# A change to a kernel

A Trainium2 kernel in raw Bass. Each change is traced through the code before it is run; then its result is given, and at the end why.

## The inputs

The reference program's inputs, by name, type and shape:

~~~text
x: float32 [5000, 128]
src: int32 [85000]
dst: int32 [85000]
L0_gnn_W: float32 [128, 128]
L0_gnn_b: float32 [128]
L1_gnn_W_edge: float32 [128, 256]
L1_gnn_W_node: float32 [128, 128]
L1_gnn_b_node: float32 [128]
L2_gnn_W1: float32 [128, 128]
L2_gnn_a_src1: float32 [16, 8]
L2_gnn_a_dst1: float32 [16, 8]
L2_gnn_b1: float32 [128]
L2_gnn_W2: float32 [128, 128]
L2_gnn_a_src2: float32 [16, 8]
L2_gnn_a_dst2: float32 [16, 8]
L2_gnn_b2: float32 [128]
L3_gnn_Wq: float32 [128, 128]
L3_gnn_bq: float32 [128]
L3_gnn_Wk: float32 [128, 128]
L3_gnn_bk: float32 [128]
L3_gnn_Wv: float32 [128, 128]
L3_gnn_bv: float32 [128]
L3_gnn_Wskip: float32 [128, 128]
L3_gnn_bskip: float32 [128]
~~~

## The kernel

This version passes the check below. Parts that the changes do not touch are left out, as marked.

~~~python
from contextlib import ExitStack
import concourse.bass as bass
from concourse import mybir
F32 = mybir.dt.float32
BF16 = mybir.dt.bfloat16
I32 = mybir.dt.int32
ALU = mybir.AluOpType
ACT = mybir.ActivationFunctionType
AX = mybir.AxisListType
P = 128
G = 8
RING = 4
H = 2
SLOTS = 8
# ... lines 15 to 17 left out
SOFTMAX_EPS = 1e-16
class Count:
    def __init__(self, sem, per=1, by=1):
        self.sem, self.per, self.by, self.base = sem, per, by, 0
    def __call__(self, r, k=None):
        return self.sem, (r * self.per + (self.per if k is None else k + 1)) * self.by + self.base
    def close(self, rounds):
        self.base += rounds * self.per * self.by
class Place:
    def __init__(self, i, k, g, n):
        self.i, self.k, self.g, self.n = i, k, g, n
        self.q = k % 2
    def plus(self, d):
        at = self.k + d
# ... lines 32 to 34 left out
def sweep(eng, n, turn, early=0, late=0):
# ... lines 36 to 44 left out
def program(nc, x, src, dst, w0, b0, w_edge, w_node, b_node, w1, as1, ad1, b1, w2, as2, ad2, b2,
            wq, bq, wk, bk, wv, bv, wskip, bskip, out):
    N, D = x.shape
    E = src.shape[0]
    T = -(-E // P)
    NB = -(-N // P)
    NP = NB * P
    STEPS = T + NB - 1
    NG = -(-STEPS // G)
    SC = -(-(NG * G) // P)
    SP_ = SC * P
    FULL, REST = N // P, N % P
    UNITS = NB // H
    HEADS1, HEADS3 = as1.shape[0], 2
    Q_SCALE = float(D // HEADS3) ** -0.5
    DH = D + HEADS1
    PLACES, STRIDE, BANK = 9, 170, 512
# ... lines 62 to 70 left out
    ctx = ExitStack()
    with ctx:
        def sb(name, shape, dt=F32):
            return ctx.enter_context(nc.sbuf_tensor(name, shape, dt))
        def sem(name):
            return ctx.enter_context(nc.semaphore(name))
        X = sb("X", [P, NB, D])
        acc = sb("acc", [P, NB + G, DH])
        nodeQ = sb("nodeQ", [P, NB, D])
        nodeD = sb("nodeD", [P, NB, 3, HEADS1], BF16)
        nodeMS = sb("nodeMS", [P, NB, 2, HEADS1])
        nodeS, nodeM = nodeMS[:, :, 0, :], nodeMS[:, :, 1, :]
# ... lines 83 to 93 left out
        ident = sb("ident", [P, P])
# ... lines 95 to 99 left out
        consts = sb("consts", [P, 4, 1])
        moments = sb("moments", [P, SLOTS, H, 8])
        wbuf = sb("wbuf", [P, 3, 4 * D])
        bias = sb("bias", [P, 8, D])
        srcI = sb("srcI", [P, RING, G], I32)
        O = sb("O", [P, 2, G, P])
        Ob = sb("Ob", [P, RING, G, P], BF16)
        Ot = sb("Ot", [P, RING, G, P], BF16)
        Ot32 = sb("Ot32", [P, 2, G, P])
        V = sb("V", [P, 2, G, DH])
# ... lines 110 to 123 left out
        newM2 = sb("newM2", [P, 2, G, HEADS1], BF16)
        diff = sb("diff", [P, 2, HEADS1])
        resc = sb("resc", [P, 2, HEADS1])
# ... lines 127 to 134 stand in the diff
        def wide(ap, n):
            return ap.unsqueeze(len(ap.shape)).to_broadcast([*ap.shape, n])
        def heads(ap, h):
            return ap.rearrange("p g (h c) -> p g h c", h=h)
# ... lines 139 to 144 left out
        def loaded(eng, which, table, g, n, most, of=None):
# ... lines 146 to 150 left out
        index, staged, onehot, onehot32, turned, onehotT, turned32, toedge, prodded, logit, logitT, segmax, segT, flagged, lastmaxed, \
            lastmax1ed, lastmax2ed, nmax, pens, tmaxed, resets, carried, forward, newMed, newM1ed, newM2ed, drop, rescale, noted, counted, \
            maxedge, belowed, bound, factor, weight, values, emptied, sums, scaled, added = credited = [
                Count(sem(name)) for name in (
# ... lines 155 to 158 left out
        noted.per = G
        ring_rows = [Count(sem(f"rows{r}"), 1, 16 * G) for r in range(RING)]
        ring_hot = [Count(sem(f"hot{r}"), 1, 16) for r in range(RING)]
# ... lines 162 to 179 stand in the diff
        work = nodeQ[:, :, :].rearrange("p b f -> p (b f)")
        vsb = work[:, 0:1024]
        row = [work[0:1, k * 1024:(k + 1) * 1024] for k in range(2, 5)]
        flatA = psA[:, :, :].rearrange("p g w -> p (g w)")
        vall = [psD[:, :, :].rearrange("p a b -> p (a b)")]
        psN = flatA[:, 0:1024].rearrange("p (a e) -> p a e", e=P)
        sidx_i = sb("sidx_i", [P, SC], I32)
        sidx = sb("sidx", [P, 5, SC])
# ... lines 188 to 194 stand in the diff
        flatG = GT[:, :, :, :].rearrange("p r g w -> p (r g w)")
        rows = [flatG[:, i * SP_:(i + 1) * SP_].rearrange("p (c e) -> p c e", c=SC) for i in range(6)]
        assert 6 * SP_ <= RING * G * 2 * D and T <= 1024 and SP_ <= 1024
        W0, WEA, WEB, WN, W1R, W2R, WQR, WKR, WVR, WSR = range(10)
        WT0, WTE, WTN = wbuf[:, 0, 0:D], wbuf[:, 0, D:3 * D], wbuf[:, 0, 3 * D:4 * D]
        WG = [wbuf[:, 1, 0:D + 2 * HEADS1], wbuf[:, 1, 2 * D:3 * D + 2 * HEADS1]]
        WX = wbuf[:, 2, :]
        e_rows = dst_pad.rearrange("(t e) -> t e", e=P)
        s_rows = src_pad.rearrange("(t e) -> t e", e=P)
        with nc.Block() as block:
            @block.sync
            def _(eng):
                eng.dma_start(dst_pad[0:E].rearrange("(a n) -> a n", a=8), dst.rearrange("(a n) -> a n", a=8))\
                   .then_inc(load_sem, 16)
                eng.dma_start(src_pad[0:E].rearrange("(a n) -> a n", a=8), src.rearrange("(a n) -> a n", a=8))\
                   .then_inc(load_sem, 16)
                eng.dma_start(X[:, 0:FULL, :], x[0:FULL * P, :].rearrange("(b p) f -> p b f", p=P)).then_inc(load_sem, 16)
                eng.wait_ge(c_sem, 3)
                eng.dma_start(X[0:REST, FULL, :], x[FULL * P:N, :]).then_inc(load_sem, 16)
                eng.dma_start(dst_pad[E:(T + 1) * P].rearrange("(a k n) -> a k n", a=1, k=2),
                              padrow[:, :, 0:((T + 1) * P - E) // 2]).then_inc(load_sem, 16)
                eng.dma_start(src_pad[E:(T + 1) * P].rearrange("(a k n) -> a k n", a=1, k=2),
                              zrow[:, :, 0:((T + 1) * P - E) // 2]).then_inc(load_sem, 16)
# ... lines 218 to 227 stand in the diff
                for c in credited:
                    c.base = RING * c.per
                    eng.sem_inc(c.sem, c.base)
                eng.memset(zrow, 0).then_inc(c_sem, 1)
                eng.memset(padrow, 2 * NP).then_inc(c_sem, 1)
                eng.memset(X[:, FULL, :], 0.0).then_inc(c_sem, 1)
                eng.memset(ident[:, :], 0.0).then_inc(c_sem, 1)
# ... lines 235 to 238 left out
                eng.affine_select(out=ident[:, :], in_=ident[:, :], compare_op=ALU.not_equal, fill=1.0,
                                  base=0, pattern=[[-1, P]], channel_multiplier=1).then_inc(c_sem, 1)
                eng.affine_select(out=hmask[:, :], in_=hmask[:, :], compare_op=ALU.is_ge, fill=0.0,
                                  base=0, pattern=[[-(D // HEADS1), HEADS1]], channel_multiplier=1).then_inc(c_sem, 1)
                eng.wait_ge(c_sem, 11)
                eng.affine_select(out=hmask[:, :], in_=hmask[:, :], compare_op=ALU.is_ge, fill=0.0,
                                  base=D // HEADS1 - 1, pattern=[[D // HEADS1, HEADS1]],
# ... lines 246 to 250 left out
            def _(eng):
# ... lines 252 to 274 left out
        with nc.Block() as block:
            @block.vector
            def _(eng):
                count = 0
                def do(op, *a, **k):
                    nonlocal count
                    if count:
                        eng.wait_ge(prepared, count)
                    op(*a, **k).then_inc(prepared, 1)
                    count += 1
# ... lines 285 to 302 left out
                for k, slot in enumerate((W1R, W2R)):
                    do(eng.tensor_copy, WG[k][:, 0:D], wraw[:, slot, :])
                for k, slot in enumerate((WKR, WVR, WQR, WSR)):
                    do(eng.tensor_copy, WX[:, k * D:(k + 1) * D], wraw[:, slot, :])
# ... lines 307 to 312 stand in the diff
                eng.wait_ge(fetched, 16 * 2 * SC)
# ... lines 314 to 405 left out
        banks = [psA[:, 2 * r:2 * r + 2, :] for r in range(4)] + [
# ... lines 407 to 414 left out
        class Home:
            def __init__(self, Y, YT, front, back):
                self.Y, self.YT, self.front, self.back = Y, YT, front, back
        slots = [slice(r * H, (r + 1) * H) for r in range(SLOTS)]
        turned_hots = Ot32[:, :, :, :].rearrange("p q g e -> p (q g) e")
# ... lines 420 to 425 stand in the diff
                r = u % SLOTS
                mine = slots[r]
# ... lines 428 to 434 left out
            def at(self, t):
                return t[:, self.u * H:(self.u + 1) * H, :]
        def units(last):
            for t in range(2 * UNITS - 1 + last):
                yield unit_at(t, usual)
# ... lines 440 to 443 left out
        def bias_row(k, width=1):
            return bias[:, k:k + width, :].rearrange("p k f -> p (k f)").unsqueeze(1).to_broadcast([P, H, width * D])
        def slot_free(eng, n, c):
            if n.u >= SLOTS:
                eng.wait_ge(*c(n.u - SLOTS))
# ... lines 449 to 451 left out
        def row_slot_free(eng, n):
            if n.u >= SLOTS:
                eng.wait_ge(*stored[n.u % SLOTS](n.u // SLOTS - 1))
        def flip_y(eng, n, c):
            for g in range(H):
                ins = eng.transpose(n.turned[:, g, :], n.Y[:, g, :], ident[:, :])
            ins.then_inc(c.sem, 1)
        def product(eng, n, w, c):
            for g in range(H):
                ins = eng.matmul(n.ps[:, g, 0:w.shape[1]], n.YT[:, g, :], w, start=True, stop=True)
            ins.then_inc(c.sem, 1)
        def store_rows(eng, n, table, of, after):
            eng.wait_ge(*after(n.u))
            eng.dma_start(n.at(table.rearrange("(b p) f -> p b f", p=P)), of[:, :, 0:table.shape[1]])\
               .then_inc(stored[n.u % SLOTS].sem, 16)
        def store_nodes(eng, u, table):
            n = Unit(u)
            eng.wait_ge(*kept(u))
            to = n.at(table.rearrange("(b p) f -> p b f", p=P))
            eng.dma_start(to[:, :, 0:D], n.at(selfX)).then_inc(rows_stored.sem, 16)
            eng.dma_start(to[:, :, D:DH], n.at(nodeS)).then_inc(rows_stored.sem, 16)
# ... lines 473 to 475 left out
        def close_stored():
            for r in range(SLOTS):
                stored[r].close(len(range(r, UNITS, SLOTS)))
# ... lines 479 to 486 left out
        def norm_root(eng, n):
            eng.wait_ge(*aggregated(n.u))
            eng.activation(n.st[2][:, 0:H].unsqueeze(2), n.moments[:, :, 1:2], ACT.Sqrt, bias=consts[:, 3, :]).then_inc(root.sem, 1)
        def norm_scale(eng, n):
            eng.wait_ge(*root(n.u))
            eng.reciprocal(n.st[1][:, 0:H], n.st[2][:, 0:H]).then_inc(inverse.sem, 1)
            eng.wait_ge(*inverse(n.u))
            eng.scalar_tensor_tensor(out=n.st[0][:, 0:H].unsqueeze(2), in0=n.moments[:, :, 0:1], scalar=-1.0,
                                     in1=n.st[1][:, 0:H].unsqueeze(2), op0=ALU.mult, op1=ALU.mult).then_inc(shifted.sem, 1)
        def norm_relu(eng, n):
            eng.wait_ge(*shifted(n.u))
            for g in range(H):
                ins = eng.activation(n.Y[:, g, :], X[:, n.u * H + g, :], ACT.Relu, bias=n.st[0][:, g:g + 1],
                                     scale=n.st[1][:, g:g + 1])
            ins.then_inc(normed.sem, 1)
        norm_counts = (stats, aggregated, root, inverse, shifted, normed)
        def copy_turned(eng, n, after, c):
            eng.wait_ge(*after(n.u))
            eng.copy(n.YT, n.turned).then_inc(c.sem, 1)
        def close(counts, rounds):
            for c in counts:
                c.close(rounds)
# ... lines 509 to 511 left out
                def _(eng):
                    for unit in units(3):
                        if n := unit(0):
                            slot_free(eng, n, normed)
                            norm_moments(eng, n)
                        if n := unit(2):
                            norm_scale(eng, n)
# ... lines 519 to 527 left out
                def _(eng):
                    for u in range(UNITS):
                        n = Unit(u)
                        store_rows(eng, n, table, n.Y, normed)
# ... lines 532 to 555 left out
            def __init__(self, table):
                self.table = table
# ... lines 558 to 598 left out
            def sync(self, eng):
                for u in range(UNITS):
                    n = Unit(u, self.home)
                    store_rows(eng, n, self.table, n.Y, kept)
            def over(self):
                close(self.counts, UNITS)
                close((own, shared), NB // G)
                close_stored()
        class MlpToGat:
            home, last, per_turn = in_mlp_pass, 7, 4
            counts = (made, biased, xnew, *norm_counts, flip2, lhs2, made2, kept)
            def __init__(self, table):
                self.table = table
# ... lines 612 to 648 left out
            def sync(self, eng):
                for u in range(UNITS):
                    store_nodes(eng, u, self.table)
            def over(self):
                close(self.counts, UNITS)
                close((own, shared), NB // G)
                rows_stored.close(2 * UNITS)
# ... lines 656 to 664 left out
        def gat_rows(eng, n):
            eng.wait_ge(*made2(n.u))
            eng.copy(n.at(nodeMS[:, :, :, :].rearrange("p b k h -> p b (k h)")), n.ps[:, :, D:D + 2 * HEADS1])
            eng.copy(n.at(selfX), n.ps[:, :, 0:D]).then_inc(kept.sem, 1)
        gat_counts = (flip2, lhs2, made2, kept)
        def weighted_mean(eng, n, h, op, eps):
            c = D // h
            of = n.at(acc)[:, :, 0:D + h].rearrange("p g (h c) -> p g h c", h=h)
            den = n.st[0][:, 0:H * h].rearrange("p (g h) -> p g h", h=h)
            eng.tensor_scalar(den.unsqueeze(3), of[:, :, :, c:c + 1], eps, None, op).then_inc(own.sem, 1)
            eng.wait_ge(*own(n.u))
            eng.reciprocal(den, den).then_inc(denom.sem, 1)
            eng.wait_ge(*denom(n.u))
# ... lines 678 to 846 stand in the diff
                eng.wait_ge(*release(p.g - RING))
# ... lines 848 to 863 left out
        def rows_to_edges(eng, p, b, half=None):
# ... lines 865 to 882 left out
        def add_to_x(eng, c):
            for q in range(4):
                part = X[:, q * NB // 4:(q + 1) * NB // 4, :]
# ... lines 886 to 918 left out
                def _(eng):
                    fetch_groups(eng, NG, table, sums)
# ... lines 921 to 1009 left out
        def mlp_pass(table, phase):
            with nc.Block() as block:
                @block.gpsimd
                def _(eng):
                    fetch_groups(eng, NG, table, prodded)
                @block.sync
                def _(eng):
                    sweep(eng, NG, lambda p: load_hots(eng, p, (onehot32,), (turned32,)))
                    phase.sync(eng)
# ... lines 1019 to 1038 left out
                def _(eng):
# ... lines 1040 to 1055 left out
                def _(eng):
                    def turn(p):
# ... lines 1058 to 1070 left out
                        begin_units(eng, phase, phase.tensor, p, 1)
                    sweep(eng, NG, turn, early=1)
                    rest_of_units(eng, phase, phase.tensor)
# ... lines 1074 to 1080 stand in the diff
            f0 = 0 if gat else D
            flatT = psT[:, :, :].rearrange("p g e -> p (g e)").bitcast(F32)
            logT, segR = flatT[0:HG, 0:P], flatT[:, P:P + HG]
            maxima = psS[:, 0:G * (h + 1)].rearrange("p (g w) -> p g w", g=G)
# ... lines 1085 to 1092 stand in the diff
                return ap.rearrange("p (h g) -> p h g", g=G)
            def act_stage(eng, p):
                b = loaded(eng, "staged", blk, p.g, G, NB - 1)
                if isinstance(p.g, int) and p.g == 0:
                    eng.wait_ge(*parted(0))
# ... lines 1098 to 1113 left out
            def act_note(eng, p):
# ... lines 1115 to 1117 left out
                for j in range(G):
                    if j:
                        eng.wait_ge(*noted(p.g, j - 1))
                    else:
                        eng.wait_ge(*noted(p.g - 1))
                    apart(eng)
                    eng.copy(at_block(nodeM, b[j], h), by_step(newM[:, p.q, 0:HG])[:, :, j]).then_inc(noted.sem, 1)
            def act_rescale(eng, p):
                eng.wait_ge(*drop(p.g))
# ... lines 1127 to 1135 stand in the diff
                eng.activation(factors, by_head(below[:, p.q, 0:HG]), ACT.Exp).then_inc(factor.sem, 1)
                eng.wait_ge(*sums(p.g - 2))
                v = V[:, p.q, :, 0:VW].rearrange("p g (h c) -> p g h c", h=h)
                eng.activation(v[:, :, :, C:C + 1], by_head(below[:, p.q, 0:HG]).unsqueeze(3), ACT.Exp).then_inc(weight.sem, 1)
# ... lines 1140 to 1176 left out
            def pe_sums(eng, p, off):
                eng.wait_ge(*values(p.g))
                eng.wait_ge(*weight(p.g))
                eng.wait_ge(*onehot32(p.g))
# ... lines 1181 to 1187 stand in the diff
                rest = shares
                eng.tensor_copy(nodeD[:, :, 0, :], top(nodeM)).then_inc(parted.sem, 1)
                eng.tensor_tensor(rest, nodeM, top(nodeM), ALU.subtract).then_inc(parted.sem, 1)
                eng.wait_ge(*parted(0, 1))
                eng.tensor_copy(nodeD[:, :, 1, :], top(rest)).then_inc(parted.sem, 1)
                eng.tensor_tensor(nodeD[:, :, 2, :], rest, top(rest), ALU.subtract).then_inc(parted.sem, 1)
                eng.tensor_tensor(nodeS, nodeS, nodeM, ALU.add).then_inc(parted.sem, 1)
# ... lines 1195 to 1220 left out
            def dve_lastmax(eng, p):
# ... lines 1222 to 1224 left out
                of, rest = lastmax[:, p.q, :, 0:h], lastmax1[:, p.q, :, 0:h]
# ... lines 1226 to 1277 left out
            def dve_add(eng, p):
# ... lines 1279 to 1281 left out
                eng.wait_ge(*added(p.g - 1))
                eng.tensor_tensor(a, a, wide(resc[:, p.q, 0:h], C + 1), ALU.mult).then_inc(scaled.sem, 1)
# ... lines 1284 to 1294 stand in the diff
                        load_hots(eng, p, (nmax, onehot32), (toedge if gat else turned32, maxedge))
                        eng.wait_ge(*segmax(p.g - RING))
                        apart(eng)
# ... lines 1298 to 1303 stand in the diff
                        if p.has(RING):
# ... lines 1305 to 1315 left out
                        if p.has(0):
                            act_weight(eng, p)
                            if gat:
# ... lines 1319 to 1324 stand in the diff
                        if p.has(-2):
# ... lines 1326 to 1331 stand in the diff
                            pe_sums(eng, p.plus(-2), off)
# ... lines 1333 to 1340 left out
                        if p.has(2):
                            if gat:
                                pe_toedge(eng, p.plus(2))
# ... lines 1344 to 1354 stand in the diff
                    eng.memset(lastmax[:, :, :, h:h + 1], 0.0)
                    eng.memset(lastmax1[:, :, :, h:h + 1], 0.0)
                    def turn(p):
# ... lines 1358 to 1368 left out
                        else:
# ... lines 1370 to 1372 left out
                            if p.has(0):
# ... lines 1374 to 1381 stand in the diff
                            dve_below(eng, p)
                        if gat and p.has(1):
                            dve_lastmax(eng, p.plus(1))
                        if p.has(0):
                            dve_values(eng, p)
# ... lines 1387 to 1398 stand in the diff
        norm_phase(T0)
        with nc.Block() as block:
            @block.vector
            def _(eng):
# ... lines 1403 to 1414 stand in the diff
          "L3_gnn_bv", "L3_gnn_Wskip", "L3_gnn_bskip"]
# ... lines 1416 to 1430 left out
~~~

## The check

Each version is built for the chip and then run in the instruction-level simulator with its race detector on. The run must end, and the outputs must be finite and agree with the reference within bounds. A version can fail by a data race, a semaphore race, a deadlock, NaN or inf, wrong values, a read of memory that it has not written, or a refusal by the build. The simulator fills memory that was never written with NaN and refuses most reads of bytes that still belong to an earlier tile.

## Change 1, to the kernel above

~~~diff
--- before.py
+++ after.py
@@ -127,8 +127,9 @@
         below = sb("below", [P, 2, G * HEADS1])
         st = sb("st", [P, 3, SLOTS, H * HEADS1])
         psT = ctx.enter_context(nc.psum_tensor("psT", [P, G, P], BF16))
-        psD = ctx.enter_context(nc.psum_tensor("psD", [P, G, P], F32))
-        psS = ctx.enter_context(nc.psum_tensor("psS", [P, 512], F32))
+        psDS = ctx.enter_context(nc.psum_tensor("psDS", [P, 3 * BANK], F32))
+        psD = psDS[:, 0:2 * BANK].rearrange("p (g e) -> p g e", g=G)
+        psS = psDS[:, 2 * BANK:3 * BANK]
         psA = ctx.enter_context(nc.psum_tensor("psA", [P, G, 256], F32))
         def top(ap):
             return ap.bitcast(BF16)[..., 1::2]
@@ -162,18 +163,19 @@
         ring_hotT = [Count(sem(f"hotT{r}"), 1, 16) for r in range(RING)]
         iota_laid = sem("iota_laid")
         ring_first = [Count(sem(f"first{r}"), 1, 16) for r in range(RING)]
-        whole, whole_exp = Count(sem("whole"), 9), Count(sem("whole_exp"), 2)
+        whole, whole_exp = Count(sem("whole"), 13), Count(sem("whole_exp"), 2)
         shared, own, denom, mean, made, biased, xnew, stats, aggregated, shifted, root, \
-            inverse, normed, flip2, lhs2, made2, kept, lowered, powered, made3, skipped, noted_rows = (
+            inverse, normed, flip2, lhs2, made2, kept, lowered, powered, made3, skipped, noted_rows, own_row = (
                 Count(sem(name)) for name in (
                     "shared", "own", "denom", "mean", "made", "biased", "xnew", "stats",
                     "aggregated", "shifted", "root", "inverse", "normed", "flip2", "lhs2", "made2",
-                    "kept", "lowered", "powered", "made3", "skipped", "noted_rows"))
+                    "kept", "lowered", "powered", "made3", "skipped", "noted_rows", "own_row"))
+        raised = Count(sem("raised"))
         stored = [Count(sem(f"stored{r}"), 1, 16) for r in range(SLOTS)]
         out_sem = sem("out_stored")
         leaned = Count(sem("leaned"), 4)
         rows_stored = Count(sem("rows_stored"), 1, 16)
-        restarted, parted = Count(sem("restarted")), Count(sem("parted"), 6)
+        restarted, parted, queried = Count(sem("restarted")), Count(sem("parted"), 6), Count(sem("queried"), 4)
         load_sem, c_sem = sem("load"), sem("const")
         zrow, padrow = (acc[0:1, 2 * k:2 * k + 2, 0:P].bitcast(I32) for k in range(2))
         rowi = [t[0:1, :, :].rearrange("p g e -> p (g e)").bitcast(I32) for t in (O[:, 0], O[:, 1])]
@@ -188,7 +190,7 @@
         tb_i = sb("tb_i", [P, 2, SC], I32)
         iota_i = sb("iota_i", [P, P], I32)
         hmask = sb("hmask", [P, HEADS1])
-        acol = sb("acol", [P, 4])
+        acol = sb("acol", [P, 6])
         adiag = sb("adiag", [P, 4, HEADS1])
         ones_row = sb("ones_row", [1, P])
         wraw = V[:, :, :, :].rearrange("p a g e -> p (a g e)")[:, 0:10 * D].rearrange("p (k f) -> p k f", f=D)
@@ -218,10 +220,11 @@
                 for slot, w in ((W0, w0), (WEA, w_edge[:, 0:D]), (WEB, w_edge[:, D:2 * D]), (WN, w_node), (W1R, w1),
                                 (W2R, w2), (WQR, wq), (WKR, wk), (WVR, wv), (WSR, wskip)):
                     eng.dma_start(wraw[:, slot, :], w).then_inc(load_sem, 16)
-                for k, b in enumerate((b0, b_node, b1, b2, bk, bv, bq, bskip)):
+                for k, b in ((0, b0), (1, b_node), (3, b2), (4, bk), (5, bv), (6, bq), (7, bskip)):
                     eng.dma_start(bias[:, k, :], b.rearrange("(a f) -> a f", a=1).to_broadcast([P, D])).then_inc(load_sem, 16)
                 for k, a in enumerate((as1, ad1, as2, ad2)):
                     eng.dma_start(acol[:, k:k + 1], a.rearrange("h (c o) -> (h c) o", o=1)).then_inc(load_sem, 16)
+                eng.dma_start(acol[:, 4:5], b1.rearrange("(f o) -> f o", o=1)).then_inc(load_sem, 16)
                 eng.wait_ge(load_sem, 16 * 28)
             @block.gpsimd
             def _(eng):
@@ -307,6 +310,7 @@
                 do(eng.tensor_scalar, bias[:, 6, :], bias[:, 6, :], Q_SCALE, None, ALU.mult)
                 do(eng.memset, acc[:, NB:NB + G, :], 0.0)
                 do(eng.memset, deg[:, :], 0.0)
+                do(eng.tensor_scalar, acol[:, 5:6], acol[:, 4:5], -1.0, None, ALU.mult)
                 eng.wait_ge(weights_turned, 2)
                 for k in range(2):
                     do(eng.tensor_copy, WG[k][:, D:D + 2 * HEADS1], psS[:, 64 * k:64 * k + 2 * HEADS1])
@@ -420,6 +424,8 @@
         beside_rows = [[GT[:, r // 2, r % 2 * 4 + 2 * k:r % 2 * 4 + 2 * k + H, D:2 * D] for r in range(SLOTS)] for k in range(2)]
         usual = Home([Ys[:, s, :] for s in slots], [YTs[:, s, :] for s in slots], banks, banks)
         in_sum_pass = Home([Y2s[:, s, :] for s in slots], [turned_hots[:, s, :] for s in slots], banks[3:4], banks[4:6])
+        in_dot_pass = Home([Ot32[:, 0, s, :] for s in slots[0:G // H]] + [Ot32[:, 1, s, :] for s in slots[0:G // H]],
+                           [None] * SLOTS, [None], [banks[0]])
         in_mlp_pass = Home(*beside_rows, [banks[2], banks[6]], [banks[3], banks[7]])
         class Unit:
             def __init__(self, u, home=usual):
@@ -678,169 +684,206 @@
             eng.tensor_tensor(heads(n.Y, h), of[:, :, :, 0:c], wide(den, c), ALU.mult).then_inc(mean.sem, 1)
         shares = prod[:, :, :].rearrange("p g e -> p (g e)")[:, 0:NB * HEADS1].rearrange("p (b h) -> p b h", b=NB)
         sums_of_weights = acc[:, 0:NB, :].rearrange("p b (h c) -> p b h c", h=HEADS1)[:, :, :, D // HEADS1:]
-        def self_shares_1(eng):
+        def shares_1(eng):
+            eng.wait_ge(*noted(NG - 1))
             eng.tensor_tensor(shares, nodeM, nodeS, ALU.max).then_inc(whole.sem, 1)
             eng.wait_ge(*whole(0, 0))
             eng.tensor_tensor(nodeM, nodeM, shares, ALU.subtract).then_inc(whole.sem, 1)
             eng.tensor_tensor(nodeS, nodeS, shares, ALU.subtract).then_inc(whole.sem, 1)
-        def self_shares_exp(eng):
+        def shares_exp(eng):
             eng.wait_ge(*whole(0, 1))
             eng.activation(nodeM, nodeM, ACT.Exp).then_inc(whole_exp.sem, 1)
             eng.wait_ge(*whole(0, 2))
             eng.activation(nodeS, nodeS, ACT.Exp).then_inc(whole_exp.sem, 1)
-        def self_shares_2(eng):
+        LAST_BLOCK = (NG - 1) * G - (T - 1)
+        def shares_2(eng, part):
+            blocks = (slice(0, LAST_BLOCK), slice(LAST_BLOCK, NB))[part]
+            s, m, own_s, w = (t[:, blocks, :] for t in (shares, nodeM, nodeS, sums_of_weights))
+            k = 3 + 5 * part
             eng.wait_ge(*whole(0, 2))
             eng.wait_ge(*whole_exp(0, 0))
-            eng.tensor_tensor(shares.unsqueeze(3), sums_of_weights, nodeM.unsqueeze(3), ALU.mult).then_inc(whole.sem, 1)
-            eng.wait_ge(*whole(0, 3))
+            eng.tensor_tensor(s.unsqueeze(3), w, m.unsqueeze(3), ALU.mult).then_inc(whole.sem, 1)
+            eng.wait_ge(*whole(0, k))
             eng.wait_ge(*whole_exp(0, 1))
-            eng.tensor_tensor(shares, shares, nodeS, ALU.add).then_inc(whole.sem, 1)
-            eng.wait_ge(*whole(0, 4))
-            eng.tensor_scalar(shares, shares, SOFTMAX_EPS, None, ALU.add).then_inc(whole.sem, 1)
-            eng.wait_ge(*whole(0, 5))
-            eng.reciprocal(shares, shares).then_inc(whole.sem, 1)
-            eng.wait_ge(*whole(0, 6))
-            eng.tensor_tensor(nodeM, nodeM, shares, ALU.mult).then_inc(whole.sem, 1)
-            eng.tensor_tensor(nodeS, nodeS, shares, ALU.mult).then_inc(whole.sem, 1)
-            eng.wait_ge(*whole(0, 8))
-        def self_and_sums(eng, n):
+            eng.scalar_tensor_tensor(out=s, in0=s, scalar=SOFTMAX_EPS, in1=own_s, op0=ALU.add, op1=ALU.add).then_inc(whole.sem, 1)
+            eng.wait_ge(*whole(0, k + 1))
+            eng.reciprocal(s, s).then_inc(whole.sem, 1)
+            eng.wait_ge(*whole(0, k + 2))
+            eng.tensor_tensor(m, m, s, ALU.mult).then_inc(whole.sem, 1)
+            eng.tensor_tensor(own_s, own_s, s, ALU.mult).then_inc(whole.sem, 1)
+            eng.wait_ge(*whole(0, k + 4))
+        def weighed_sums(eng, n):
             c = D // HEADS1
             of = n.at(acc)[:, :, 0:DH].rearrange("p g (h c) -> p g h c", h=HEADS1)
-            eng.tensor_tensor(heads(n.Y, HEADS1), of[:, :, :, 0:c], wide(n.at(nodeM), c), ALU.mult).then_inc(own.sem, 1)
+            eng.tensor_tensor(heads(n.Y, HEADS1), of[:, :, :, 0:c], wide(n.at(nodeM), c), ALU.mult).then_inc(mean.sem, 1)
+        def weighed_self(eng, n):
+            c = D // HEADS1
             eng.tensor_tensor(heads(n.Y2, HEADS1), heads(n.at(selfX), HEADS1), wide(n.at(nodeS), c), ALU.mult)\
-               .then_inc(denom.sem, 1)
-            eng.wait_ge(*denom(n.u))
-            eng.tensor_tensor(n.Y, n.Y, n.Y2, ALU.add).then_inc(mean.sem, 1)
-        def plus_row(eng, n, k):
-            eng.wait_ge(*mean(n.u))
-            eng.tensor_tensor(n.Y, n.Y, bias_row(k), ALU.add).then_inc(biased.sem, 1)
-        def gat_to_gat(table):
-            with nc.Block() as block:
-                @block.vector
-                def _(eng):
-                    self_shares_1(eng)
-                    self_shares_2(eng)
-                    for unit in units(8):
-                        if n := unit(0):
-                            slot_free(eng, n, flip2)
-                            self_and_sums(eng, n)
-                            plus_row(eng, n, 2)
-                            eng.wait_ge(*biased(n.u))
-                            eng.tensor_scalar(n.Y2, n.Y, 0.0, None, ALU.min).then_inc(lowered.sem, 1)
-                        if n := unit(4):
-                            eng.wait_ge(*powered(n.u))
-                            eng.scalar_tensor_tensor(out=n.Y, in0=n.Y2, scalar=-1.0, in1=n.Y, op0=ALU.add,
-                                                     op1=ALU.max).then_inc(normed.sem, 1)
-                @block.scalar
-                def _(eng):
-                    self_shares_exp(eng)
-                    for unit in units(8):
-                        if n := unit(2):
-                            eng.wait_ge(*lowered(n.u))
-                            eng.activation(n.Y2, n.Y2, ACT.Exp).then_inc(powered.sem, 1)
-                        if n := unit(6):
-                            copy_turned(eng, n, flip2, lhs2)
-                        if n := unit(8):
-                            gat_rows(eng, n)
-                @block.tensor
-                def _(eng):
-                    for unit in units(8):
-                        if n := unit(6):
-                            slot_free(eng, n, kept)
-                            eng.wait_ge(*normed(n.u))
-                            flip_y(eng, n, flip2)
-                        if n := unit(8):
-                            eng.wait_ge(*lhs2(n.u))
-                            product(eng, n, WG[1], made2)
-                @block.sync
-                def _(eng):
-                    for u in range(UNITS):
-                        store_nodes(eng, u, table)
-            close((whole, whole_exp), 1)
-            close((own, denom, mean, biased, lowered, powered, normed, *gat_counts), UNITS)
-            rows_stored.close(2 * UNITS)
-        def gat_to_dot(table):
-            with nc.Block() as block:
-                @block.vector
-                def _(eng):
-                    self_shares_1(eng)
-                    self_shares_2(eng)
-                    for unit in units(8):
-                        if n := unit(0):
-                            slot_free(eng, n, flip2)
-                            self_and_sums(eng, n)
-                            eng.wait_ge(leaned.sem, leaned.base)
-                            eng.wait_ge(*mean(n.u))
-                            eng.tensor_tensor(n.at(X), n.at(X), n.Y, ALU.add).then_inc(xnew.sem, 1)
-                        if n := unit(1):
-                            eng.wait_ge(*xnew(n.u))
-                            norm_moments(eng, n)
-                        if n := unit(2):
-                            norm_scale(eng, n)
-                        if n := unit(6):
-                            row_slot_free(eng, n)
-                            eng.wait_ge(*made2(n.u))
-                            eng.tensor_tensor(n.R, n.ps, bias_row(4, 2), ALU.add).then_inc(kept.sem, 1)
-                        if n := unit(8):
-                            eng.wait_ge(*made3(n.u))
-                            eng.scalar_tensor_tensor(out=n.at(nodeQ), in0=n.ps[:, :, 0:D], scalar=Q_SCALE, in1=bias_row(6),
-                                                     op0=ALU.mult, op1=ALU.add).then_inc(lowered.sem, 1)
-                            eng.tensor_tensor(n.at(X), n.ps[:, :, D:2 * D], n.at(X), ALU.add).then_inc(skipped.sem, 1)
-                @block.scalar
-                def _(eng):
-                    self_shares_exp(eng)
-                    for unit in units(8):
-                        if n := unit(1):
-                            norm_root(eng, n)
-                        if n := unit(2):
-                            norm_relu(eng, n)
-                        if n := unit(4):
-                            copy_turned(eng, n, flip2, lhs2)
-                @block.tensor
-                def _(eng):
-                    for unit in units(8):
-                        if n := unit(4):
-                            slot_free(eng, n, lowered)
-                            slot_free(eng, n, skipped)
-                            eng.wait_ge(*normed(n.u))
-                            flip_y(eng, n, flip2)
-                        if n := unit(5):
-                            eng.wait_ge(*lhs2(n.u))
-                            product(eng, n, WX[:, 0:2 * D], made2)
-                        if n := unit(7):
-                            eng.wait_ge(*kept(n.u))
-                            product(eng, n, WX[:, 2 * D:4 * D], made3)
-                @block.sync
-                def _(eng):
-                    for u in range(UNITS):
-                        n = Unit(u)
-                        store_rows(eng, n, table, n.R, kept)
-            close((whole, whole_exp), 1)
-            close((own, denom, mean, xnew, *norm_counts, flip2, lhs2, made2, kept, made3, lowered, skipped), UNITS)
-            close_stored()
-        def dot_to_out():
-            with nc.Block() as block:
-                @block.vector
-                def _(eng):
-                    for u in range(UNITS):
-                        n = Unit(u)
-                        if not u:
-                            eng.wait_ge(leaned.sem, leaned.base)
-                        slot_free(eng, n, xnew)
-                        weighted_mean(eng, n, HEADS3, ALU.max, SOFTMAX_EPS)
+               .then_inc(own_row.sem, 1)
+        class GatToGat:
+            counts = (mean, own_row, flip2, powered, lowered, lhs2, made2, kept)
+            def __init__(self, table):
+                self.table = table
+            def vector_1(self, eng):
+                shares_1(eng)
+            def vector_2(self, eng):
+                eng.wait_ge(*added(NG - 2))
+                shares_2(eng, 0)
+            def vector(self, eng):
+                eng.wait_ge(*added(NG - 1))
+                shares_2(eng, 1)
+                for unit in units(8):
+                    if n := unit(5):
+                        slot_free(eng, n, made2)
+                        eng.wait_ge(*powered(n.u))
+                        eng.tensor_scalar(n.Y2, n.Y2, -1.0, None, ALU.add).then_inc(lowered.sem, 1)
+                        eng.wait_ge(*lowered(n.u))
+                        eng.scalar_tensor_tensor(out=n.YT, in0=n.turned, scalar=acol[:, 4:5], in1=n.Y2, op0=ALU.add,
+                                                 op1=ALU.max).then_inc(lhs2.sem, 1)
+                    if n := unit(0):
+                        slot_free(eng, n, flip2)
+                        weighed_sums(eng, n)
+                        slot_free(eng, n, lhs2)
+                        weighed_self(eng, n)
+            def gpsimd(self, eng):
+                pass
+            def scalar(self, eng):
+                shares_exp(eng)
+                for unit in units(8):
+                    if n := unit(8):
+                        gat_rows(eng, n)
+                    if n := unit(3):
+                        eng.wait_ge(*flip2(n.u))
+                        eng.activation(n.Y2, n.turned, ACT.Relu, bias=acol[:, 5:6], scale=-1.0).then_inc(raised.sem, 1)
+                        eng.wait_ge(*raised(n.u))
+                        eng.activation(n.Y2, n.Y2, ACT.Exp, scale=-1.0).then_inc(powered.sem, 1)
+            def tensor(self, eng):
+                for unit in units(8):
+                    if n := unit(6):
+                        eng.wait_ge(*lhs2(n.u))
+                        product(eng, n, WG[1], made2)
+                    if n := unit(2):
+                        slot_free(eng, n, kept)
                         eng.wait_ge(*mean(n.u))
+                        eng.wait_ge(*own_row(n.u))
+                        for g in range(H):
+                            eng.matmul(n.turned[:, g, :], n.Y[:, g, :], ident[:, :], start=True, stop=False)
+                            ins = eng.matmul(n.turned[:, g, :], n.Y2[:, g, :], ident[:, :], start=False, stop=True)
+                        ins.then_inc(flip2.sem, 1)
+            def sync(self, eng):
+                for u in range(UNITS):
+                    store_nodes(eng, u, self.table)
+            def over(self):
+                close((whole, whole_exp), 1)
+                close((raised, *self.counts), UNITS)
+                rows_stored.close(2 * UNITS)
+        class GatToDot:
+            counts = (mean, own_row, biased, xnew, *norm_counts, flip2, lhs2, made2, kept, made3, lowered, skipped)
+            def __init__(self, table):
+                self.table = table
+            def vector_1(self, eng):
+                shares_1(eng)
+            def vector_2(self, eng):
+                eng.wait_ge(*added(NG - 2))
+                shares_2(eng, 0)
+            def vector(self, eng):
+                eng.wait_ge(*added(NG - 1))
+                shares_2(eng, 1)
+                for unit in units(8):
+                    if n := unit(0):
+                        slot_free(eng, n, flip2)
+                        weighed_sums(eng, n)
+                        weighed_self(eng, n)
+                        eng.wait_ge(*mean(n.u))
+                        eng.wait_ge(*own_row(n.u))
+                        eng.tensor_tensor(n.Y, n.Y, n.Y2, ALU.add).then_inc(biased.sem, 1)
+                        eng.wait_ge(*biased(n.u))
+                        eng.wait_ge(leaned.sem, leaned.base)
                         eng.tensor_tensor(n.at(X), n.at(X), n.Y, ALU.add).then_inc(xnew.sem, 1)
-                @block.sync
-                def _(eng):
-                    whole_rows = out[0:FULL * P, :].rearrange("(b p) f -> p b f", p=P)
-                    for u in range(UNITS - 1):
-                        eng.wait_ge(*xnew(u))
-                        eng.dma_start(whole_rows[:, u * H:(u + 1) * H, :], X[:, u * H:(u + 1) * H, :]).then_inc(out_sem, 16)
-                    eng.wait_ge(*xnew(UNITS - 1))
-                    eng.dma_start(whole_rows[:, (UNITS - 1) * H:FULL, :], X[:, (UNITS - 1) * H:FULL, :]).then_inc(out_sem, 16)
-                    eng.dma_start(out[FULL * P:N, :], X[0:REST, FULL, :]).then_inc(out_sem, 16)
-                    eng.wait_ge(out_sem, 16 * (UNITS + 1))
-            close((own, denom, mean, xnew), UNITS)
+                    if n := unit(1):
+                        eng.wait_ge(*xnew(n.u))
+                        norm_moments(eng, n)
+                    if n := unit(2):
+                        norm_scale(eng, n)
+                    if n := unit(6):
+                        row_slot_free(eng, n)
+                        eng.wait_ge(*made2(n.u))
+                        eng.tensor_tensor(n.R, n.ps, bias_row(4, 2), ALU.add).then_inc(kept.sem, 1)
+                    if n := unit(8):
+                        eng.wait_ge(*lowered(n.u))
+                        eng.tensor_tensor(n.at(X), n.ps[:, :, D:2 * D], n.at(X), ALU.add).then_inc(skipped.sem, 1)
+            def gpsimd(self, eng):
+                pass
+            def scalar(self, eng):
+                shares_exp(eng)
+                for unit in units(8):
+                    if n := unit(1):
+                        norm_root(eng, n)
+                    if n := unit(2):
+                        norm_relu(eng, n)
+                    if n := unit(4):
+                        copy_turned(eng, n, flip2, lhs2)
+                    if n := unit(8):
+                        eng.wait_ge(*made3(n.u))
+                        eng.activation(n.at(nodeQ), n.ps[:, :, 0:D], ACT.Copy, scale=Q_SCALE).then_inc(lowered.sem, 1)
+            def tensor(self, eng):
+                for unit in units(8):
+                    if n := unit(4):
+                        slot_free(eng, n, lowered)
+                        slot_free(eng, n, skipped)
+                        eng.wait_ge(*normed(n.u))
+                        flip_y(eng, n, flip2)
+                    if n := unit(5):
+                        eng.wait_ge(*lhs2(n.u))
+                        product(eng, n, WX[:, 0:2 * D], made2)
+                    if n := unit(7):
+                        eng.wait_ge(*kept(n.u))
+                        product(eng, n, WX[:, 2 * D:4 * D], made3)
+            def sync(self, eng):
+                for u in range(UNITS):
+                    n = Unit(u)
+                    store_rows(eng, n, self.table, n.R, kept)
+            def over(self):
+                close((whole, whole_exp), 1)
+                close(self.counts, UNITS)
+                close_stored()
+        class DotToOut:
+            counts = (own, denom, mean, xnew)
+            EARLY = 4
+            def unit(self, eng, u):
+                n = Unit(u, in_dot_pass)
+                slot_free(eng, n, xnew)
+                weighted_mean(eng, n, HEADS3, ALU.max, SOFTMAX_EPS)
+                eng.wait_ge(*mean(n.u))
+                eng.wait_ge(leaned.sem, leaned.base)
+                eng.tensor_tensor(n.at(X), n.at(X), n.Y, ALU.add).then_inc(xnew.sem, 1)
+            def vector_1(self, eng):
+                pass
+            def vector_2(self, eng):
+                eng.wait_ge(*added(NG - 2))
+                for u in range(self.EARLY):
+                    self.unit(eng, u)
+            def vector(self, eng):
+                eng.wait_ge(*added(NG - 1))
+                for u in range(self.EARLY, UNITS):
+                    self.unit(eng, u)
+            def gpsimd(self, eng):
+                pass
+            def scalar(self, eng):
+                pass
+            def tensor(self, eng):
+                pass
+            def sync(self, eng):
+                whole_rows = out[0:FULL * P, :].rearrange("(b p) f -> p b f", p=P)
+                for u in range(UNITS - 1):
+                    eng.wait_ge(*xnew(u))
+                    eng.dma_start(whole_rows[:, u * H:(u + 1) * H, :], X[:, u * H:(u + 1) * H, :]).then_inc(out_sem, 16)
+                eng.wait_ge(*xnew(UNITS - 1))
+                eng.dma_start(whole_rows[:, (UNITS - 1) * H:FULL, :], X[:, (UNITS - 1) * H:FULL, :]).then_inc(out_sem, 16)
+                eng.dma_start(out[FULL * P:N, :], X[0:REST, FULL, :]).then_inc(out_sem, 16)
+                eng.wait_ge(out_sem, 16 * (UNITS + 1))
+            def over(self):
+                close(self.counts, UNITS)
         def fetch_groups(eng, n, table, release):
             tables_stored(eng)
             def turn(p):
@@ -1074,7 +1117,7 @@
             close((index, onehot32, turned32, toedge, prodded, values, sums, added), NG)
             rows_closed(NG)
             phase.over()
-        def softmax_pass(kind, table, h, to_x=None):
+        def softmax_pass(kind, table, h, phase, to_x=None):
             gat = kind == "gat"
             HG, C = h * G, D // h
             VW = D + h
@@ -1085,8 +1128,11 @@
             edge_max = psS[:, 256:256 + HG].rearrange("p (g h) -> p g h", g=G)
             dst_logits = psD[:, :, :].rearrange("p g e -> p (g e)")[:, 0:HG].rearrange("p (g h) -> p g h", g=G)
             factors = flatA[:, 3 * BANK:3 * BANK + HG].rearrange("p (g h) -> p g h", g=G)
-            places = flatA[:, 0:3 * BANK].rearrange("p (m e) -> p m e", e=BANK)[:, :, 0:3 * STRIDE]\
-                .rearrange("p m (n w) -> p m n w", w=STRIDE)[:, :, :, 0:VW]
+            sums_at, last_sums_at = flatA[:, 0:3 * BANK], psDS[:, :]
+            places, last_places = (t.rearrange("p (m e) -> p m e", e=BANK)[:, :, 0:3 * STRIDE]
+                                   .rearrange("p m (n w) -> p m n w", w=STRIDE)[:, :, :, 0:VW] for t in (sums_at, last_sums_at))
+            def is_last(p):
+                return isinstance(p.g, int) and p.g == NG - 1
             def by_head(ap):
                 return ap.rearrange("p (g h) -> p g h", g=G)
             def by_step(ap):
@@ -1127,9 +1173,14 @@
                 eng.wait_ge(*scaled(p.g - 2))
                 eng.activation(resc[:, p.q, 0:h], diff[:, p.q, 0:h], ACT.Exp).then_inc(rescale.sem, 1)
             def act_empty(eng, p):
-                eng.wait_ge(*added(p.g - 1))
+                if is_last(p):
+                    eng.wait_ge(*prodded(p.g))
+                    eng.wait_ge(*belowed(p.g))
+                else:
+                    eng.wait_ge(*added(p.g - 1))
                 apart(eng)
-                eng.copy(places, consts[:, 0:1, :].unsqueeze(1).to_broadcast([P, 3, 3, VW])).then_inc(emptied.sem, 1)
+                eng.copy(last_places if is_last(p) else places, consts[:, 0:1, :].unsqueeze(1).to_broadcast([P, 3, 3, VW]))\
+                   .then_inc(emptied.sem, 1)
             def act_weight(eng, p):
                 eng.wait_ge(*bound(p.g))
                 eng.wait_ge(*values(p.g - 1))
@@ -1181,7 +1232,8 @@
                 eng.wait_ge(*emptied(p.g))
                 apart(eng)
                 for j in range(G):
-                    ins = eng.matmul(flatA[:, bass.ds(off[j], VW)], O[:, p.q, j, :], V[:, p.q, j, 0:VW], start=False,
+                    to = (last_sums_at if is_last(p) else sums_at)[:, bass.ds(off[j], VW)]
+                    ins = eng.matmul(to, O[:, p.q, j, :], V[:, p.q, j, 0:VW], start=False,
                                      stop=j == G - 1, skip_group_check=True)
                 ins.then_inc(sums.sem, 1)
             def dve_parts(eng):
@@ -1284,11 +1336,12 @@
                 eng.wait_ge(*sums(p.g))
                 eng.wait_ge(*scaled(p.g))
                 to = acc[:, bass.ds(b[0], PLACES), 0:VW].rearrange("p (m n) w -> p m n w", n=3)
-                eng.tensor_tensor(to, to, places, ALU.add).then_inc(added.sem, 1)
+                eng.tensor_tensor(to, to, last_places if is_last(p) else places, ALU.add).then_inc(added.sem, 1)
             with nc.Block() as block:
                 @block.gpsimd
                 def _(eng):
                     fetch_groups(eng, NG, table, values)
+                    phase.gpsimd(eng)
                 @block.sync
                 def _(eng):
                     def turn(p):
@@ -1298,6 +1351,7 @@
                         eng.dma_start(first[0:HG, p.k, :], first_drams[h][bass.ds(p.g * HG, HG), :])\
                            .then_inc(ring_first[p.k].sem, 16)
                     sweep(eng, NG, turn)
+                    phase.sync(eng)
                 @block.scalar
                 def _(eng):
                     def turn(p):
@@ -1319,6 +1373,7 @@
                                 act_note(eng, p)
                             act_onehot32(eng, p)
                     sweep(eng, NG, turn, early=RING, late=1)
+                    phase.scalar(eng)
                 @block.tensor
                 def _(eng):
                     def turn(p):
@@ -1326,6 +1381,8 @@
                             off = pe_places(eng, p.plus(-2))
                         if not gat and p.has(2):
                             b = loaded(eng, "blocks", blk, p.g + 2, G, NB - 1)
+                            if isinstance(p.g, int) and p.g == -2:
+                                eng.wait_ge(*queried(0))
                         if p.has(0):
                             pe_maxima(eng, p)
                         if p.has(-2):
@@ -1344,11 +1401,17 @@
                             else:
                                 rows_to_edges(eng, p.plus(2), b, 1)
                     sweep(eng, NG, turn, early=2, late=2)
+                    phase.tensor(eng)
                 @block.vector
                 def _(eng):
                     tables_stored(eng)
                     if gat:
                         dve_parts(eng)
+                    else:
+                        for q in range(4):
+                            part = nodeQ[:, q * NB // 4:(q + 1) * NB // 4, :]
+                            eng.tensor_tensor(part, part, bias[:, 6:7, :].to_broadcast([P, NB // 4, D]), ALU.add)\
+                               .then_inc(queried.sem, 1)
                     restart(eng)
                     if to_x is not None:
                         add_to_x(eng, to_x)
@@ -1374,8 +1437,13 @@
                                 dve_pen(eng, p)
                                 dve_tmax(eng, p)
                                 dve_max(eng, p)
+                        after_all = isinstance(p.g, int) and p.g == NG
+                        if after_all:
+                            phase.vector_1(eng)
                         if p.has(-2):
                             dve_add(eng, p.plus(-2))
+                        if after_all:
+                            phase.vector_2(eng)
                         if p.has(1):
                             dve_segmax(eng, p.plus(1))
                         if p.has(0):
@@ -1387,12 +1455,13 @@
                         if not gat and p.has(1):
                             dve_lastmax(eng, p.plus(1))
                     sweep(eng, NG, turn, early=2, late=2)
+                    phase.vector(eng)
             close((index, onehot32, toedge, prodded, logit, logitT, segmax, segT, flagged, lastmaxed,
                    lastmax1ed, lastmax2ed, nmax, pens, tmaxed, resets, carried, forward, newMed, newM1ed, newM2ed, drop, rescale,
                    maxedge, belowed, bound, factor, weight, values, emptied, sums, scaled, added, *([staged, noted] if gat else [turned32])), NG)
             rows_closed(NG)
-            if gat:
-                parted.close(1)
+            phase.over()
+            (parted if gat else queried).close(1)
             for k in range(RING):
                 ring_first[k].close(len(range(k, NG, RING)))
         T0, T1, T2, T3, T4 = tables
@@ -1403,12 +1472,9 @@
                 eng.wait_ge(first_stored, 16 * (HEADS1 + HEADS3))
         sum_pass(T0, SumToMlp(T1))
         mlp_pass(T1, MlpToGat(T2))
-        softmax_pass("gat", T2, HEADS1)
-        gat_to_gat(T3)
-        softmax_pass("gat", T3, HEADS1, to_x=3)
-        gat_to_dot(T4)
-        softmax_pass("dot", T4, HEADS3, to_x=7)
-        dot_to_out()
+        softmax_pass("gat", T2, HEADS1, GatToGat(T3))
+        softmax_pass("gat", T3, HEADS1, GatToDot(T4), to_x=3)
+        softmax_pass("dot", T4, HEADS3, DotToOut(), to_x=7)
 INPUTS = ["x", "src", "dst", "L0_gnn_W", "L0_gnn_b", "L1_gnn_W_edge", "L1_gnn_W_node", "L1_gnn_b_node",
           "L2_gnn_W1", "L2_gnn_a_src1", "L2_gnn_a_dst1", "L2_gnn_b1", "L2_gnn_W2", "L2_gnn_a_src2",
           "L2_gnn_a_dst2", "L2_gnn_b2", "L3_gnn_Wq", "L3_gnn_bq", "L3_gnn_Wk", "L3_gnn_bk", "L3_gnn_Wv",
~~~

### Trace

1. Hunks in order.
- psD and psS become views of one three-bank tensor psDS.
- `whole` goes from 9 to 13; own_row, raised and queried are new.
- acol grows to 6 columns. b1 moves from bias row 2 to `acol[:, 4:5]`, with its negative in column 5.
- in_dot_pass is a new Home over Ot32.
- Three closing blocks become GatToGat, GatToDot and DotToOut, run inside softmax_pass.
- The last group's sums go to psDS instead of psA.
- nodeQ's bias add moves to the start of the dot pass.
- vector_1 and vector_2 enter DVE's turn NG.

2. PSUM space. psT is 8*128*2 = 2 KiB, psDS is 3*512*4 = 6 KiB, psA is 8*256*4 = 8 KiB. The sum is 16 KiB, eight banks, which is the whole of PSUM as before. psD keeps two banks and psS one.

3. Load count. 6 + 10 + 7 + 4 + 1 = 28, so `wait_ge(load_sem, 16 * 28)` still covers every load. The printed user of bias row 2 was `plus_row(eng, n, 2)`, now removed; rows 3, 4 to 5, 6 and 7 are loaded. Column 4 is written by the DMA, column 5 by a `do` in the setup.

4. `whole`. shares_1 makes increments 0 to 2. Part 0 has k=3: product index 3, add 4, reciprocal 5, two multiplies 6 and 7, with waits on 3, 4, 5 and 7. Part 1 has k=8 and ends at 12. The total is 13, which agrees. Folding eps into scalar_tensor_tensor computes (s+eps)+own, the same value.

5. Does part 0 read acc blocks that the last group still changes? A step s pairs a tile and a block, and STEPS = T+NB-1 says tile+block=s, so from s=(NG-1)*8 on, block >= (NG-1)*8-(T-1) = LAST_BLOCK. As NG*8 >= T+NB-1, LAST_BLOCK >= NB-8. The last dve_add starts at b[0], at or above that. Part 0 waits `added(NG - 2)`; part 1 waits `added(NG - 1)`. For dot, EARLY=4 units cover blocks 0 to 7, clear when NB >= 16; more than SLOTS units at H=2 are plainly provided for. Disjoint.

6. Deadlock at turn NG? DVE there runs vector_1 (waits noted(NG-1)), dve_add(NG-2), then vector_2, which needs whole_exp. whole_exp comes from ACT after its sweep (late=1, ending at turn NG). ACT's last act_empty waits prodded and belowed of NG-1, made by DVE in turn NG-1 or earlier; act_rescale waits scaled(g-2), also earlier. Nothing printed on ACT needs added(NG-1). PE's sums(NG-2) comes in its turn NG and needs values and weight of NG-2. PE's sums(NG-1), one turn later, needs emptied(NG-1), which ACT gives without DVE's turn NG+1. No cycle in the printed waits.

7. Last group in psDS. act_empty, pe_sums and dve_add all choose by is_last, which asks for a Python int. PE and DVE call with plus(-2), so group NG-1 falls in the late turn NG+1. ACT's call site and sweep's body are left out; late=1 fits plus(-1) at turn NG, a peeled turn. Should ACT meet NG-1 as a register, the zeroing would hit the wrong banks; no printed line shows that.

8. Are psD and psS free when ACT clears them? dst_logits in psD are consumed by prodded; maxima and edge_max in psS go into the below chain, closed by belowed. Both are waited at NG-1, and PE has no group NG to write. The bodies of dve_below and dve_values are left out. The sums use start=False: by the Trainium skill's page on PSUM a matmul without first_mm adds where the bit is set and overwrites where it is clear, and a zero seed is safe either way. The copy fills 3*170 = 510 columns per bank, VW of each place, and off indexes the same layout. `emptied` orders ACT before PE, and `sums` orders PE before DVE.

9. nodeM and shares. vector_1 waits all G notes of the last group, so ACT has written its last nodeM. `shares` lies in prod, whose last-group work on DVE, if any, lies in turn NG-1 or earlier; readers beyond that are in left-out lines.

10. GatToGat, unit 0, then unit 8. DVE writes Y and Y2, giving mean and own_row; PE waits both. Two matmuls per g against ident give Y.T + Y2.T. For g=0: start, then accumulate; g=1's start then clears the bank's bits, but g=0 is complete, so nothing is lost. flip2 lets ACT write max(-x-b1,0) over Y2, already read by PE; `raised` orders the in-place exp(-.), giving exp(min(x+b1,0)). DVE waits powered, subtracts 1, waits lowered, takes max with turned+b1: ELU, one PSUM input. ACT's read of turned precedes powered, so no bank overlap. product overwrites the bank after lhs2. Unit 8 waits flip2(0) for Y, lhs2(0) for Y2, made2(0) for YT, kept(0) for the bank. Every reuse is waited.

11. Order in GatToGat: DVE stage 5 needs ACT stage 3, which needs PE stage 2, which needs DVE stage 0, each at an earlier turn of that unit. PE stage 6 precedes stage 2 within a turn, but belongs to an older unit. No cycle. gat_rows overwrites nodeMS and selfX of unit u only after made2(u), so after both weighed reads.

12. GatToDot. ACT copies ps[0:D]*Q_SCALE to nodeQ, then lowered; DVE waits lowered before touching that bank, so no ACT-DVE collision. PE's slot_free waits lowered and skipped. The bias is missing there: is it restored? In the dot pass DVE adds bias row 6, already scaled by Q_SCALE, in four parts; queried has per=4 and PE waits `queried(0)` at p.g == -2, its first turn with early=2, in program order before later turns. The parts cover NB when NB divides by 4; `NB // G` closes imply 8. parted and queried are closed under their own kind.

13. DotToOut. Y lies in Ot32[:, 0] and then [:, 1]. Does the turned32 of NG-1 still have a reader? In the dot pass PE uses it in rows_to_edges before DVE's prodded(NG-1), which DVE has passed by turn NG. Unit 8 waits xnew(0). Unit's handling of `[None]` is left out; the separate `[banks[0]]` suggests only one side is sliced.

14. Overlap from dropped block ends. The weighed sums into Y follow added(NG-1), hence sums(NG-1), PE's last work, hence the fetched data of the last group. store_nodes and store_rows wait kept or normed; the next pass waits through tables_stored. Closes cover raised, own_row and all listed counts.

15. Weighing: no fault follows from a printed line. The riskiest new access is ACT's zeroing of psDS for group NG-1, closed by `eng.wait_ge(*prodded(p.g))` and `eng.wait_ge(*belowed(p.g))`. What remains is hidden aliasing and sweep's peeling; a race there would be the likeliest failure. The forecast is a pass.

Verdict before the run: it passes the check (chance of passing: 73 in 100).

### Result

The version passed the check. It also gave the right result on a Trainium2 chip.

## Why change 1 passed

A near version failed with a data race:

~~~text
RaceCondition: Single-core race (core 0)
READ(acc) without proper synchronization with prior op WRITE(acc) which is DVE instruction #2701, but this READ is only synchronized with DVE instructions through #2700.
Prior Instruction I-14118 : DVE TensorTensor wait:S[scaled]>=92 out=[dt.float32@acc_set:R[DVE_tmp_14114][[6912, 128], [1, 1296]]] in=[dt.float32@acc_set:R[DVE_tmp_14114][[6912, 128], [1, 1296]], dt.float32@psDS_set:[[1536, 128], [512, 3], [170, 3], [1, 144]]] op=AluOpType.add  update:S[added]++1
[cut]
~~~

From that version to this one:

~~~diff
--- before.py
+++ after.py
@@ -728,6 +728,8 @@
                 shares_1(eng)
             def vector_2(self, eng):
+                eng.wait_ge(*added(NG - 2))
                 shares_2(eng, 0)
             def vector(self, eng):
+                eng.wait_ge(*added(NG - 1))
                 shares_2(eng, 1)
                 for unit in units(8):
@@ -783,6 +785,8 @@
                 shares_1(eng)
             def vector_2(self, eng):
+                eng.wait_ge(*added(NG - 2))
                 shares_2(eng, 0)
             def vector(self, eng):
+                eng.wait_ge(*added(NG - 1))
                 shares_2(eng, 1)
                 for unit in units(8):
@@ -857,7 +861,9 @@
                 pass
             def vector_2(self, eng):
+                eng.wait_ge(*added(NG - 2))
                 for u in range(self.EARLY):
                     self.unit(eng, u)
             def vector(self, eng):
+                eng.wait_ge(*added(NG - 1))
                 for u in range(self.EARLY, UNITS):
                     self.unit(eng, u)
~~~

The closing phases now run on DVE inside the softmax pass, right behind the adds that they read. The danger is `dve_add` for group NG-1, `eng.tensor_tensor(to, to, last_places if is_last(p) else places, ALU.add)`, followed on the same queue by `shares_2(eng, 1)`, whose first product reads `sums_of_weights`, a view of `acc`. The queue issues in order, but the Trainium skill's VectorE page says its drain does not make a same-engine read-after-write safe. A semaphore wait is needed, and `eng.wait_ge(*added(NG - 1))` in `vector` supplies it.

The near version lacked that line. Its message names a DVE add with input `psDS_set` and output `acc_set` as the write, known only through #2700 when it is #2701. Of the adds into acc, only the last group's reads psDS. The width 144 rules out the two-head pass, which has the same D and fewer heads. The reader is not named; likely it is part 1's product in GatToGat, the first such pass. The message supplies the race, and the code and skill page supply the rule.

Part 0 and the early dot units have `added(NG - 2)`; what their omission would do is not shown by this message. In the old kernel the closing work stood in a separate `nc.Block()` after the pass.

The trace in hindsight. Step 5 decided it: "part 1 waits `added(NG - 1)`" is the line that the near version lacked, and its block bound holds, since LAST_BLOCK >= NB-8. It did not say why two DVE instructions need a wait at all.

One figure is false. Step 8: "The copy fills 3*170 = 510 columns per bank". It writes 3*VW, which is 432 at the message's width of 144; 510 is only the span cut out.

Steps 7, 8, 9 and 13 rested partly on left-out lines: ACT's call of `act_empty`, the DVE bodies, prod's readers and Unit's handling of `[None]`. The pass settles those doubts for the simulated input, and the chip run gave the right result.

To carry over. When closing work moves out of its own block to just behind the last accumulation on the same VectorE queue, check that each first read of the accumulator waits on the count of the last add that can touch those blocks.
